# A change to a kernel

A Trainium2 kernel in raw Bass. Each change is traced through the code before it is run; then its result is given, and at the end why.

## The kernel

This version passes the check below. Parts that the changes do not touch are left out, as marked.

~~~python
from contextlib import ExitStack
import numpy as np
import concourse.bass as bass
from concourse import mybir
P = 128
S = 2048
D = 128
H = 16
DK = D // H
NT = S // P
CW = 512
NC = S // CW
TC = CW // P
GH = 4
NG = H // GH
VW = 32
REL = 128
E0, HID0, SH0 = 8, 512, 2
# ... lines 19 to 21 left out
PARTS = 3
QK_ROWS = PARTS * PARTS * DK
EPS = 1e-5
DECAY = 0.01 * 0.01
CLAMP = 10000.0
SCALE = (1.0 / float(np.sqrt(np.float32(DK))), 1.0 / (float(np.sqrt(np.float32(D))) + 1e-8))
# ... lines 28 to 42 left out
SCORE_BUFS = 3
PROB_BUFS = 3
EXP0 = SCORE_BUFS + 1
AV0 = 2 * NGRP
# ... lines 47 to 52 stand in the diff
def adaln_two_layers(nc, t, out):
    with ExitStack() as ctx:
        names = set()
        def sb(name, shape, dt=F32, scope=ctx):
            return scope.enter_context(nc.sbuf_tensor("sb_" + name, shape, dt))
        def sem(name):
            assert name not in names
            names.add(name)
            return ctx.enter_context(nc.semaphore(name))
        ctx.enter_context(nc.allow_non_contiguous_dma(reason="small vectors, one element a partition"))
        ps = ctx.enter_context(nc.psum_tensor("ps", [P, 8, CW], F32))
        x = sb("x", [P, NT, D])
        hT = sb("hT", [P, S])
        ao = sb("ao", [P, NT, D])
        vall = sb("vall", [P, NT, D])
# ... lines 68 to 92 left out
        dup = sb("dup", [P, 2, CW])
# ... lines 94 to 100 left out
        wq1 = sb("wq1", [P, D])
        wk1 = sb("wk1", [P, D])
        wv1 = sb("wv1", [P, D])
        wo1 = sb("wo1", [P, D])
        wdn1 = sb("wdn1", [P, 32])
        wup1 = sb("wup1", [32, 2, D])
# ... lines 107 to 115 left out
        with ExitStack() as a0:
# ... lines 117 to 131 left out
            onehw = sb("onehw", [BIAS_ROWS, S], BF16, scope=a0)
            ktab = sb("ktab", [BIAS_ROWS, H, NT], scope=a0)
            ktab2 = sb("ktab2", [BIAS_ROWS, H, NT], scope=a0)
            with ExitStack() as s0:
                relt = sb("relt", [P, 3, H], scope=s0)
                relf = sb("relf", [H, 2 * REL + 1], scope=s0)
                relsq = sb("relsq", [H, 2 * REL + 1], scope=s0)
                relv = sb("relv", [H, TROW], scope=s0)
                wmod_sb = [sb(f"wmod{L}", [P, 6 * D], scope=s0) for L in range(2)]
                q32_0 = sb("q32_0", [P, 2, 2, CW], scope=s0)
                sq_0 = sb("sq_0", [P, 2, 2, CW], BF16, scope=s0)
                r1_0 = sb("r1_0", [P, 4, CW], scope=s0)
                pp_0 = sb("pp_0", [P, 4, PARTS, CW], BF16, scope=s0)
            with ExitStack() as s0:
                pr0 = sb("pr0", [P, PROB_BUFS, 2, 2, CW], scope=s0)
                tb0 = sb("tb0", [P, 2, GH, BAND], scope=s0)
                ot0 = sb("ot0", [P, CW], scope=s0)
                qst0 = sb("qst0", [P, 2, 1, GH, CW], BF16, scope=s0)
                kst0 = sb("kst0", [P, 2, 1, GH, S], BF16, scope=s0)
                vh0 = sb("vh0", [P, 2, NT, GH, VW], scope=s0)
            with ExitStack() as s0:
                oT_0 = sb("oT_0", [P, 2, CW], scope=s0)
# ... lines 154 to 159 stand in the diff
                g_qt = sb("g_qt", [DK, P], scope=s0)
                g_s = sb("g_s", [P, S], scope=s0)
                g_pt = sb("g_pt", [P, S], scope=s0)
                g_strip = sb("g_strip", [P, STRIP], scope=s0)
                g_tb = sb("g_tb", [P, BAND], scope=s0)
                g_m = sb("g_m", [P, 4], scope=s0)
        with ExitStack() as a1:
# ... lines 167 to 173 left out
            b21 = sb("b21", [E1, M1], scope=a1)
            wc2s = sb("wc2s", [M1 + 1, ENC1], scope=a1)
            wdec = sb("wdec", [P, 2, D], scope=a1)
            bdec = sb("bdec", [P, D], scope=a1)
# ... lines 178 to 194 stand in the diff
                oT_1 = sb("oT_1", [P, 2, CW], scope=s1)
                yT_1 = sb("yT_1", [P, 2, CW], scope=s1)
                sp_e = sb("sp_e", [P, 2, 2, CW], scope=s1)
                contT = sb("contT", [M1 + 1, S], scope=s1)
                wT1 = sb("wT1", [E1, S], scope=s1)
                hbuf1 = sb("hbuf1", [P, E1, CW], scope=s1)
                ymul = sb("ymul", [P, 2, E1, M1], scope=s1)
                eo = sb("eo", [P, 2, TC, M1], scope=s1)
                eoT = sb("eoT", [M1 + 1, 2, CW], scope=s1)
                dec = sb("dec", [P, 2, TC, D], scope=s1)
                fo = sb("fo", [P, NC, TC, D], scope=s1)
            with ExitStack() as s1:
                h_k = sb("h_k", [DK, S], scope=s1)
                h_q = sb("h_q", [DK, S], scope=s1)
                h_qt = sb("h_qt", [DK, P], scope=s1)
                h_s = sb("h_s", [P, S], scope=s1)
                h_m = sb("h_m", [P, S], scope=s1)
                h_r = sb("h_r", [P, S], scope=s1)
                h_pt = sb("h_pt", [P, S], scope=s1)
                h_strip = sb("h_strip", [P, STRIP], scope=s1)
                h_st = sb("h_st", [P, 4], scope=s1)
        q32, sq, oT, yT = (q32_0, q32_1), (sq_0, sq_1), (oT_0, oT_1), (yT_0, yT_1)
        r1, pp = (r1_0, r1_1), (pp_0, pp_1)
        qparts = [nc.dram_tensor(f"qparts{L}", (L + 1, PARTS, PARTS, D, S), BF16, kind="Internal").ap() for L in range(2)]
        kparts = [nc.dram_tensor(f"kparts{L}", (L + 1, H, PARTS, DK, S), BF16, kind="Internal").ap() for L in range(2)]
        qkf = [nc.dram_tensor(f"qkf{L}", (2, D, S), F32, kind="Internal").ap() for L in range(2)]
        relrows = nc.dram_tensor("relrows", (H, P, TROW), F32, kind="Internal").ap()
        ld_x = [sem(f"ld_x{c}") for c in range(NC)]
        ld_mod, ld_att0, ld_rel, ld_att1, ld_ffn0, ld_ffn1 = (sem(n) for n in (
# ... lines 224 to 230 left out
        xn_ready, ln_psum, hT_ready = sem("xn_ready"), sem("ln_psum"), sem("hT_ready")
# ... lines 232 to 235 left out
        qk_psum = sem("qk_psum")
        q32_ready = sem("q32_ready")
        kv_psum, kv_read, lat_psum, lat_ready = sem("kv_psum"), sem("kv_read"), sem("lat_psum"), sem("lat_ready")
        v_psum = [sem(f"v_psum{L}") for L in Ls]
        v_ready = [sem(f"v_ready{L}") for L in Ls]
        w32_ready = sem("w32_ready")
# ... lines 242 to 255 left out
        group_ready = [sem(f"group_ready{L}") for L in Ls]
# ... lines 257 to 282 left out
        h_psum, h_act, y0_psum, y0_read = sem("h_psum"), sem("h_act"), sem("y0_psum"), sem("y0_read")
# ... lines 284 to 308 left out
        def bank(b):
            return ps[:, b, :]
        def tile4(b):
            return ps[:, b, :].rearrange("p (t d) -> p t d", t=TC)
        block = ctx.enter_context(nc.Block())
        @block.sync
        def _(sp):
            def load(dst, src, done):
                sp.dma_start(dst, src).then_inc(done, 16)
# ... lines 318 to 340 left out
            for e in range(E0):
                load(w10[:, e, :], t["L0_ffn_W1"][e], ld_ffn0)
                load(w20[:, e, :, :], t["L0_ffn_W2"][e].rearrange("(k p) d -> p k d", p=P), ld_ffn0)
            for e in range(SH0):
                load(w10[:, E0 + e, :], t["L0_ffn_sW1"][e], ld_ffn0)
                load(w20[:, E0 + e, :, :], t["L0_ffn_sW2"][e].rearrange("(k p) d -> p k d", p=P), ld_ffn0)
            load(b10[:, 0:E0, :], t["L0_ffn_b1"].rearrange("e (k p) -> p e k", p=P), ld_ffn0)
            load(b10[:, E0:, :], t["L0_ffn_sb1"].rearrange("e (k p) -> p e k", p=P), ld_ffn0)
            load(b20[0:E0, :], t["L0_ffn_b2"], ld_ffn0)
# ... lines 350 to 355 stand in the diff
                sp.dma_start(relrows[GH * h4:GH * (h4 + 1)], v).then_inc(relrows_stored, 16)
            def stores(L, c):
                for u in range(2):
                    n = 2 * c + u
                    sp.wait_ge(q32_ready, 2 * NC * L + n + 1)
                    sp.dma_start(qkf[L][u, :, CW * c:CW * (c + 1)], q32[L][:, c % 2, u, :]).then_inc(qkf_st[L][n % 4], 16)
                for u in range(NSPLIT[L]):
                    n = NSPLIT[L] * c + u
                    sp.wait_ge(split_done[L], n + 1)
                    for a in range(PARTS):
                        src = pp[L][:, n % 4, a, :]
                        if u % 2 == 0:
                            dst = qparts[L][u // 2, a, :, :, CW * c:CW * (c + 1)].rearrange("r p n -> p r n")
                            src = src.unsqueeze(1).to_broadcast([P, PARTS, CW])
                        else:
                            dst = kparts[L][u // 2, :, a, :, CW * c:CW * (c + 1)]
                        sp.dma_start(dst, src).then_inc(parts_st[L][n % 4], 16)
            def stack_loads(L, v, u, dst, col0, n, head0, done):
                for hh in range(GH):
                    head = head0 + hh
                    if u == 0:
                        a = qparts[L]
                        src = bass.AP(a.tensor, a.offset + v * PARTS * PARTS * D * S + head * DK * S + col0,
                                      [[D * S, PARTS * PARTS], [S, DK], [1, n]])
                    else:
                        a = kparts[L]
                        src = bass.AP(a.tensor, a.offset + (v * H + head) * PARTS * DK * S + col0,
                                      [[0, PARTS], [S, PARTS * DK], [1, n]])
                    sp.dma_start(dst(hh)[QROW[L]:ROWS[L], :], src).then_inc(done, 16)
            def parts_complete(L):
                for s in range(4):
                    sp.wait_ge(parts_st[L][s], 16 * PARTS * NSPLIT[L] * NC // 4)
                    sp.wait_ge(qkf_st[L][s], 16 * 2 * NC // 4)
            def fast(L):
# ... lines 390 to 398 left out
                def queries(m):
# ... lines 400 to 405 left out
                    if L == 0:
                        src = onehw[:, c0:c0 + CW].unsqueeze(1).to_broadcast([BIAS_ROWS, GH, CW])
# ... lines 408 to 416 left out
            def general(L, k_, q_):
                with sp.Fori(0, H) as h:
                    for u, dst in ((1, k_), (0, q_)):
                        if u == 1:
                            sp.wait_ge(g_fin[L], h * NT + 1)
                        a = bass.AP(qkf[L].tensor, qkf[L].offset + u * D * S + h * (DK * S), [[S, DK], [1, S]])
                        sp.dma_start(dst[:], a).then_inc(g_load[L], 16)
# ... lines 424 to 426 left out
            for c in range(NC):
                stores(0, c)
# ... lines 429 to 431 left out
            sp.wait_ge(flag_ready, 1)
            fv = sp.value_load(flag[0:1, 0:1])
            with sp.If(fv > 0):
# ... lines 435 to 445 stand in the diff
            load(bs2c[:], t["L1_ffn_b_s2c"].rearrange("(p a) -> p a", a=1), ld_ffn1)
            load(wr1[0:M1, :], t["L1_ffn_Wr"], ld_ffn1)
            load(wr1[M1:, :], row("L1_ffn_br", E1, 1), ld_ffn1)
# ... lines 449 to 452 left out
            load(wc2s[0:M1, :], t["L1_ffn_W_c2s"], ld_ffn1)
            load(wc2s[M1:, :], row("L1_ffn_b_c2s", ENC1, 1), ld_ffn1)
            load(wdec[:], t["L1_ffn_W_dec"].rearrange("(a p) d -> p a d", p=P), ld_ffn1)
# ... lines 456 to 463 stand in the diff
            with sp.If(fv > 0):
                fast(1)
            with sp.Else():
# ... lines 467 to 472 left out
        order0 = [E0, E0 + 1] + list(range(E0))
        def y_index(n):
            c, j = divmod(n, len(order0))
            return (E0 + 1) * c + max(j - 1, 0)
# ... lines 477 to 479 left out
        def _(pool):
# ... lines 481 to 485 left out
            def iota(dst, pattern, base, mult):
                return nc.gpsimd.iota(dst, pattern, base, mult, allow_small_or_imprecise_dtypes=True)
            link(nc.gpsimd.memset(ident[:], 0.0))
            link(nc.gpsimd.affine_select(out=ident[:], in_=ident[:], compare_op=ALU.not_equal, fill=1.0, base=0,
# ... lines 490 to 508 left out
            pool.wait_ge(ld_ffn0, 16 * (2 * (E0 + SH0) + 6))
# ... lines 510 to 517 left out
            def fill(L):
                nc.gpsimd.memset(vh[L][:].rearrange("p a k h w -> p (a k h w)"), 0.0).then_inc(vh_filled[L], 1)
                pool.wait_ge(vh_filled[L], 1)
                nc.gpsimd.memset(vh[L][:, :, :, :, DK:DK + 1].rearrange("p a k h w -> p (a k) h w"), 1.0)\
                  .then_inc(vh_filled[L], 1)
            def group(L, g):
                p_ = g % 2
                if L == 0:
                    for hh in range(GH):
                        nc.gpsimd.tensor_copy(
                            kst0[0:BIAS_ROWS, p_, 0, hh, :].rearrange("p (k n) -> p k n", n=P),
                            ktab[:, g * GH + hh, :].unsqueeze(2).to_broadcast([BIAS_ROWS, NT, P]))
                if g == 0:
                    pool.wait_ge(vh_filled[L], 2)
                    pool.wait_ge(v_ready[L], NC)
                nc.gpsimd.tensor_copy(
                    vh[L][:, p_, :, :, 0:DK],
                    vall[:, :, g * (GH * DK):(g + 1) * (GH * DK)].rearrange("p k (h d) -> p k h d", h=GH))\
                  .then_inc(group_ready[L], 1)
            def fast(L):
                for g in range(1, NG):
                    pool.wait_ge(av_done[L], g * NGRP + (AV0 - NGRP))
                    group(L, g)
            def general1():
                iota(h_strip[:], [[-1, STRIP]], (NT - 1) * P, 1).then_inc(g_strip_ready[1], 1)
            fill(0)
            pool.wait_ge(ktab_ready, 1)
            group(0, 0)
            pool.wait_ge(flag_ready, 1)
# ... lines 547 to 557 stand in the diff
        @block.scalar
        def _(act):
            def modcol(L, j):
                return mod[:, L, j:j + 1]
            def ln_out(L, second, c):
                m = NC * ln_pass(L, second) + c
                act.wait_ge(ln_psum, m + 1)
                nc.scalar.activation(hT[:, CW * c:CW * (c + 1)], bank(6), ACT.Identity,
                                     bias=modcol(L, 3 * second), scale=modcol(L, 3 * second + 1)).then_inc(hT_ready, 1)
            def q32_slot(L, c, u):
                n = 2 * c + u
                if n >= 4:
                    act.wait_ge(qkf_st[L][n % 4], 16 * (n // 4))
                    act.wait_ge(split_done[L], NSPLIT[L] * (c - 1))
                    act.wait_ge(nrm_psum, 2 * NC * L + 2 * (c - 1))
                return q32[L][:, c % 2, u, :]
            def square(L, c, u):
                nc.scalar.activation(sq[L][:, c % 2, u, :], q32[L][:, c % 2, u, :], ACT.Square).then_inc(sq_ready, 1)
            def first_part(L, n, src):
                if n >= 4:
                    act.wait_ge(parts_st[L][n % 4], 16 * PARTS * (n // 4))
                nc.scalar.copy(pp[L][:, n % 4, 0, :], src).then_inc(p1_ready[L], 1)
            def second_part(L, n):
                act.wait_ge(r1_ready[L], n + 1)
                nc.scalar.copy(pp[L][:, n % 4, 1, :], r1[L][:, n % 4, :]).then_inc(p2_ready[L], 1)
            def project0(c):
                for u in range(2):
                    act.wait_ge(qk_psum, 2 * c + u + 1)
                    dst = q32_slot(0, c, u)
                    bias, scale = (bqs[:, 0:1], SCALE[0]) if u == 0 else (bqk[:, 1:2], 1.0)
                    nc.scalar.activation(dst, bank(3 * (c % 2) + u), ACT.Identity, bias=bias, scale=scale)\
                      .then_inc(q32_ready, 1)
                    act.wait_ge(q32_ready, 2 * c + u + 1)
                    first_part(0, 2 * c + u, dst)
# ... lines 592 to 617 stand in the diff
                        g = 2 * i + p_
                        nfix = 0
                        for gi, (qc, kb) in enumerate(groups):
                            for pair in range(2):
# ... lines 622 to 632 left out
            def general(L):
                g_row = (g_s, h_s)[L]
                st = (g_m, h_st)[L]
                if L == 1:
# ... lines 637 to 639 left out
                    nc.scalar.activation(h_strip[:], h_strip[:], ACT.Exp, scale=-DECAY).then_inc(g_strip_ready[1], 1)
# ... lines 641 to 651 left out
            def projected(L):
                for c in range(NC):
# ... lines 654 to 656 left out
                    nc.scalar.copy(oT[L][:, c % 2, :], bank(c)).then_inc(oT_ready, 1)
                for c in range(NC):
                    ln_out(L, 1, c)
            act.wait_ge(ld_mod, 16 * 4)
            nc.scalar.activation(cexp[:], ccol[:], ACT.Exp, scale=-1.0).then_inc(silu_exp, 1)
            act.wait_ge(consts, 1)
            nc.scalar.activation(dup[:, 0, :], dup[:, 0, :], ACT.Exp, scale=-DECAY).then_inc(decays, 1)
            nc.scalar.activation(dup[:, 1, :], dup[:, 1, :], ACT.Exp, scale=DECAY).then_inc(decays, 1)
            act.wait_ge(decays, 3)
            nc.scalar.activation(dtri[:], dtri[:], ACT.Exp, scale=2 * DECAY).then_inc(decays, 1)
            act.wait_ge(mod_done, 1)
            act.wait_ge(ld_att0, 16 * 5)
            ln_out(0, 0, 0)
            for c in range(NC):
                if c + 1 < NC:
                    ln_out(0, 0, c + 1)
# ... lines 673 to 677 left out
            act.wait_ge(ld_ffn0, 16 * (2 * (E0 + SH0) + 6))
            for n in range(NC * len(order0)):
                e = order0[n % len(order0)]
                if n >= HB:
                    act.wait_ge(y0_psum, y_index(n - HB) + 1)
                for k in range(KT0):
# ... lines 684 to 694 stand in the diff
            for c in range(NC):
                for a in range(2):
                    act.wait_ge(enc_psum, 2 * c + a + 1)
                    if c >= 2:
                        act.wait_ge(cont_psum, c - 1)
                    nc.scalar.activation(sp_e[:, c % 2, a, :], bank(2 * (c % 2) + a), ACT.Sigmoid,
# ... lines 701 to 703 left out
            def expand1(c):
# ... lines 705 to 707 left out
                nc.scalar.copy(eoT[0:M1, c % 2, :], ps[0:M1, 5, :]).then_inc(eoT_ready, 1)
                for a in range(2):
# ... lines 710 to 712 left out
                    nc.scalar.activation(sp_e[:, c % 2, a, :], bank(6 + a), ACT.Sigmoid).then_inc(exp1_act, 1)
            for c in range(NC):
                if c:
                    act.wait_ge(yy_psum, TC * c)
                for e in range(E1):
                    act.wait_ge(hh_psum, E1 * c + e + 1)
                    nc.scalar.activation(hbuf1[:, e, :], bank((E1 * c + e) % 2), ACT.Relu).then_inc(hh_act, 1)
# ... lines 720 to 723 left out
        def _(pe):
            mm, tr = nc.tensor.matmul, nc.tensor.transpose
            def ln_transpose(L, second, c):
                m = NC * ln_pass(L, second) + c
                pe.wait_ge(xn_ready, m + 1)
                if m:
                    pe.wait_ge(hT_ready, m)
# ... lines 731 to 738 stand in the diff
                        pe.wait_ge(nrm_read, 2 * NC * L + i)
                    mm(bank(7), headones[:], sq[L][:, c % 2, u, :], start=True, stop=True).then_inc(nrm_psum, 1)
            def project0(c):
                b = 3 * (c % 2)
                cols = slice(CW * c, CW * (c + 1))
                pe.wait_ge(hT_ready, c + 1)
                if c >= 2:
                    pe.wait_ge(q32_ready, 2 * (c - 1))
                    pe.wait_ge(v_ready[0], c - 1)
                for u in range(2):
                    mm(bank(b + u), wqkv[:, D * u:D * (u + 1)], hT[:, cols], start=True, stop=True)\
                      .then_inc(qk_psum, 1)
                for k in range(TC):
# ... lines 752 to 775 stand in the diff
            def fast(L):
                def scores(g, p_, i, gi):
                    qc, kb = groups[gi]
                    if gi == 0:
                        pe.wait_ge(k_loaded[L][p_], i * KLOADS[L] + KLOADS[L])
                        pe.wait_ge(group_ready[L], g + 1)
                    if gi % NT == 0:
                        pe.wait_ge(q_loaded[L][qc % 2], g * (2 * QLOADS[L]) + QLOADS[L] * (qc // 2 + 1))
                    for pair in range(2):
# ... lines 785 to 788 left out
                        for hh in range(2):
                            head = 2 * pair + hh
                            for v, lo, hi in ((1, 0, nlo), (0, nlo, CW)):
                                if lo < hi:
                                    last = mm(ps[:, b + hh, lo:hi],
# ... lines 794 to 796 left out
                def values(g, p_, gi):
# ... lines 798 to 801 left out
                    for h in range(GH):
                        last = mm(ps[VW * h:VW * (h + 1), 6 + qc % 2, :], vh[L][:, p_, kb, h, :],
# ... lines 804 to 856 left out
            def projected(L):
# ... lines 858 to 862 left out
                def product(c):
# ... lines 864 to 866 left out
                    mm(bank(4 + c % 2), wo[:], oT[L][:, c % 2, :], start=True, stop=True).then_inc(y_psum, 1)
# ... lines 868 to 911 left out
            ln_transpose(0, 0, 0)
            for c in range(NC):
                if c + 1 < NC:
                    ln_transpose(0, 0, c + 1)
                project0(c)
                norms(0, c)
# ... lines 918 to 920 left out
            pe.wait_ge(ld_ffn0, 16 * (2 * (E0 + SH0) + 6))
            for c in range(NC):
                pe.wait_ge(hT_ready, NC + c + 1)
                for k in range(TC):
                    last = mm(ps[:, 7, E0 * (TC * c + k):E0 * (TC * c + k + 1)],
                              hT[:, CW * c + P * k:CW * c + P * (k + 1)], rw0[:], start=True, stop=True)
                last.then_inc(gate_psum, 1)
            def hidden0(n):
                c, j = divmod(n, len(order0))
                for k in range(KT0):
# ... lines 931 to 933 left out
                    mm(bank(i % 3), w10[:, order0[j], P * k:P * (k + 1)], hT[:, CW * c:CW * (c + 1)],
                       start=True, stop=True).then_inc(h_psum, 1)
            def output0(n):
                c, j = divmod(n, len(order0))
                if j == 0:
# ... lines 939 to 948 stand in the diff
                        terms = [(n - 1, order0[0]), (n, order0[1])]
                    else:
                        terms = [(n, order0[j])]
                    every = [(m, e, q) for m, e in terms for q in range(KT0)]
                    for a, (m, e, q) in enumerate(every):
                        last = mm(dst, hbuf0[:, m % HB, q, toks], w20[:, e, q, :],
                                  start=(j > 1 and a == 0), stop=(a == len(every) - 1))
                last.then_inc(y0_psum, 1)
            hidden0(0)
            hidden0(1)
# ... lines 959 to 975 stand in the diff
            pe.wait_ge(ld_ffn1, 16 * 16)
            def encode(c):
                pe.wait_ge(hT_ready, 3 * NC + c + 1)
                for a in range(2):
                    if c >= 2:
                        pe.wait_ge(enc_act, 2 * (c - 2) + a + 1)
                    mm(bank(2 * (c % 2) + a), wenc[:, P * a:P * (a + 1)], hT[:, CW * c:CW * (c + 1)],
                       start=True, stop=True).then_inc(enc_psum, 1)
            def contract(c):
# ... lines 985 to 987 left out
                for a in range(2):
                    last = mm(ps[0:M1, 4 + c % 2, :], ws2c[:, a, :], sp_e[:, c % 2, a, :], start=(a == 0), stop=(a == 1))
                last.then_inc(cont_psum, 1)
            def route(c):
                pe.wait_ge(cont_ready, c + 1)
                for k in range(TC):
                    last = mm(ps[:, 7, E1 * (TC * c + k):E1 * (TC * c + k + 1)],
# ... lines 995 to 1054 left out
        def _(dve):
# ... lines 1056 to 1061 left out
            def rsqrt(var):
                link(v.tensor_scalar(rs_v[:], var, EPS, None, ALU.add))
                link(v.tensor_single_scalar(rs_i[:], rs_v[:].bitcast(I32), 1, op=ALU.logical_shift_right))
                link(v.tensor_scalar(rs_y[:].bitcast(I32), rs_i[:], -1.0, MAGIC, ALU.mult, ALU.add))
                for _ in range(3):
                    link(v.scalar_tensor_tensor(rs_t[:], rs_y[:], -0.5, rs_y[:], ALU.mult, ALU.mult))
                    link(v.tensor_tensor(rs_t[:], rs_t[:], rs_v[:], ALU.mult))
                    link(v.scalar_tensor_tensor(rs_y[:], rs_t[:], 1.5, rs_y[:], ALU.add, ALU.mult))
# ... lines 1070 to 1077 left out
            def ln(L, second, c):
                m = NC * ln_pass(L, second) + c
                moments(lambda k: x[:, TC * c + k, :], c)
                if m >= 2:
                    dve.wait_ge(ln_psum, m - 1)
                for k in range(TC):
                    last = v.tensor_scalar(xn[:, m % 2, k, :], x[:, TC * c + k, :], meanvar[:, TC * c + k, 0:1],
                                           rs_y[:, k:k + 1], ALU.subtract, ALU.mult)
                last.then_inc(xn_ready, 1)
            def remainder(L, n, src):
                dve.wait_ge(p1_ready[L], n + 1)
                v.tensor_tensor(r1[L][:, n % 4, :], src, pp[L][:, n % 4, 0, :], ALU.subtract).then_inc(r1_ready[L], 1)
            def third_part(L, n):
# ... lines 1091 to 1098 stand in the diff
                for u in range(2):
                    remainder(0, 2 * c + u, q32[0][:, c % 2, u, :])
                dve.wait_ge(v_psum[0], c + 1)
                v.tensor_tensor(vall[:, TC * c:TC * (c + 1), :], tile4(3 * (c % 2) + 2),
                                bvrow[:].unsqueeze(1).to_broadcast([P, TC, D]), ALU.add).then_inc(v_ready[0], 1)
# ... lines 1104 to 1127 stand in the diff
                if L == 1:
                    link(v.memset(pm[:, 1:2], 0.0))
                link(v.scalar_tensor_tensor(pm[:, 0:1], pm[:, 2:3], 1.0 / SCORE_LIMIT ** 2, pm[:, 3:4], ALU.mult, ALU.mult))
# ... lines 1131 to 1138 stand in the diff
                def fix(g, p_, gi):
                    qc, kb = groups[gi]
                    f = fix_of(L, qc, kb)
                    if not f:
                        return
                    for pair in range(2):
# ... lines 1145 to 1153 left out
                        v.tensor_tensor(s_, s_, other, (ALU.add, ALU.mult)[L]).then_inc(fixed[L], 1)
                def copy_out(g, qc):
                    dve.wait_ge(av_done[L], g * NGRP + (AV0 + NT * (qc + 1)))
                    v.tensor_copy(ot[L][:], bank(6 + qc % 2)).then_inc(acc_copied[L], 1)
                def normalise(g, qc):
                    acc = ps[:, 6 + qc % 2, :].rearrange("p (t h w) -> p t h w", t=TC, h=GH)
# ... lines 1160 to 1163 left out
                    dst = ao[:, TC * qc:TC * (qc + 1), bass.ds(g * (GH * DK), GH * DK)]
                    v.tensor_tensor(dst.rearrange("p t (h d) -> p t h d", h=GH), acc[:, :, :, 0:DK],
                                    o_.unsqueeze(3).to_broadcast([P, TC, GH, DK]), ALU.mult).then_inc(acc_free[L], 1)
# ... lines 1167 to 1237 left out
            def projected(L):
# ... lines 1239 to 1248 left out
                def add(c):
                    dve.wait_ge(yback_psum, NC * L + c + 1)
                    xc = x[:, TC * c:TC * (c + 1), :]
                    v.tensor_tensor(xc, xc, tile4(c), ALU.add).then_inc(x_added, 1)
# ... lines 1253 to 1270 left out
            def place(L):
# ... lines 1272 to 1278 left out
                v.tensor_tensor(wgt[:, :, 0:8], eq1[:], eq2[:], ALU.add).then_inc(w_ready, 1)
            def copy_weights(L, n, dst):
                for c in range(NC):
                    dve.wait_ge(wT_psum, NC * L + c + 1)
                    v.tensor_copy(dst[:, CW * c:CW * (c + 1)], ps[0:n, 6 + c % 2, :]).then_inc(wT_ready, 1)
# ... lines 1284 to 1306 left out
            v.tensor_scalar(bqs[:], bqk[:, 0:1], SCALE[0], None, ALU.mult).then_inc(mod_done, 1)
# ... lines 1308 to 1316 left out
            def bias_rows():
# ... lines 1318 to 1338 left out
                v.tensor_tensor(ktab[:], ktab[:], ktab2[:], ALU.add).then_inc(ktab_ready, 1)
            for c in range(NC):
                if c + 1 < NC:
                    dve.wait_ge(ld_x[c + 1], 16)
                    ln(0, 0, c + 1)
# ... lines 1344 to 1350 left out
            link(v.tensor_tensor(gts[:], ps[:, 7, 0:NT * E0].rearrange("p (a b) -> p a b", b=E0),
                                 rb0[:].unsqueeze(1).to_broadcast([P, NT, E0]), ALU.add))
# ... lines 1353 to 1355 left out
            link(v.tensor_scalar(gsm[:, :, 0], gsm[:, :, 1], 1.0, None, ALU.add))
# ... lines 1357 to 1359 left out
            copy_weights(0, E0 + SH0, wT0)
            for c in range(NC):
                for j in range(1, len(order0)):
                    n = len(order0) * c + j
                    y = y_index(n)
                    dve.wait_ge(y0_psum, y + 1)
                    if y:
# ... lines 1367 to 1386 stand in the diff
            link(v.memset(contT[M1:, :], 1.0))
            link(v.memset(eoT[M1:, :, :], 1.0))
            dve.wait_ge(ld_ffn1, 16 * 16)
            for c in range(NC):
                dve.wait_ge(cont_psum, c + 1)
                v.tensor_scalar(contT[0:M1, CW * c:CW * (c + 1)], ps[0:M1, 4 + c % 2, :], bs2c[:, 0:1], None, ALU.add)\
# ... lines 1393 to 1395 left out
            link(v.tensor_tensor(x[:], x[:], lnbr[:].unsqueeze(1).to_broadcast([P, NT, D]), ALU.add))
# ... lines 1397 to 1403 left out
            link(v.tensor_reduce(gsm[:, :, 1], gts[:], AX, ALU.add))
# ... lines 1405 to 1407 left out
            link(v.tensor_tensor(gsm[:, :, 0], mx8[:, :, 0], mx8[:, :, 1], ALU.add))
# ... lines 1409 to 1413 left out
            def gather1(c):
# ... lines 1415 to 1425 left out
                v.tensor_tensor(eo[:, c % 2, :, :], eo[:, c % 2, :, :],
                                ps[:, 4, 0:TC * M1].rearrange("p (t m) -> p t m", t=TC), ALU.add).then_inc(eo_ready, 1)
            def finish1(c):
# ... lines 1429 to 1439 left out
                v.tensor_tensor(fo[:, c, :, :], d_, x[:, TC * c:TC * (c + 1), :], ALU.add).then_inc(fo_ready, 1)
# ... lines 1441 to 1458 left out
~~~

## The check

Each version is built for the chip and then run in the instruction-level simulator with its race detector on. The run must end, and the outputs must be finite and agree with the reference within bounds. A version can fail by a data race, a semaphore race, a deadlock, NaN or inf, wrong values, a read of memory that it has not written, or a refusal by the build. The simulator fills memory that was never written with NaN and refuses most reads of bytes that still belong to an earlier tile.

## Change 1, to the kernel above

~~~diff
--- before.py
+++ after.py
@@ -47,6 +47,7 @@
 ACC0 = 2
 GEN0 = 1
 TURN_AT, COPY_AT, NORM_AT = 4, 2, 6
+J1 = 3
 HB = 3
 def last_use(k, bufs, n):
     return k - bufs if k >= bufs else max(j for j in range(n) if j % bufs == k) - n
@@ -154,6 +155,13 @@
                 yT_0 = sb("yT_0", [P, 2, CW], scope=s0)
                 hbuf0 = sb("hbuf0", [P, HB, KT0, CW], scope=s0)
                 wT0 = sb("wT0", [E0 + SH0, S], scope=s0)
+                q32_1 = sb("q32_1", [P, 2, 2, CW], scope=s0)
+                sq_1 = sb("sq_1", [P, 2, 2, CW], BF16, scope=s0)
+                lat = sb("lat", [32, 2, CW], scope=s0)
+                w32 = sb("w32", [P, 4, CW], scope=s0)
+                r1_1 = sb("r1_1", [P, 4, CW], scope=s0)
+                pp_1 = sb("pp_1", [P, 4, PARTS, CW], BF16, scope=s0)
+                kv32 = sb("kv32", [P, 2, CW], scope=s0)
             with ExitStack() as s0:
                 g_k = sb("g_k", [DK, S], scope=s0)
                 g_q = sb("g_q", [DK, S], scope=s0)
@@ -178,17 +186,9 @@
             lngr = sb("lngr", [P, D], scope=a1)
             lnbr = sb("lnbr", [P, D], scope=a1)
             with ExitStack() as s1:
-                q32_1 = sb("q32_1", [P, 2, 2, CW], scope=s1)
-                sq_1 = sb("sq_1", [P, 2, 2, CW], BF16, scope=s1)
-                lat = sb("lat", [32, 2, CW], scope=s1)
-                w32 = sb("w32", [P, 4, CW], scope=s1)
-                r1_1 = sb("r1_1", [P, 4, CW], scope=s1)
-                pp_1 = sb("pp_1", [P, 4, PARTS, CW], BF16, scope=s1)
-                kv32 = sb("kv32", [P, 2, CW], scope=s1)
-            with ExitStack() as s1:
+                vh1 = sb("vh1", [P, 2, NT, GH, VW], scope=s1)
                 kst1 = sb("kst1", [P, 2, 2, GH, S], BF16, scope=s1)
                 qst1 = sb("qst1", [P, 2, 2, GH, CW], BF16, scope=s1)
-                vh1 = sb("vh1", [P, 2, NT, GH, VW], scope=s1)
                 pr1 = sb("pr1", [P, PROB_BUFS, 2, 2, CW], scope=s1)
                 ot1 = sb("ot1", [P, CW], scope=s1)
             with ExitStack() as s1:
@@ -350,6 +350,10 @@
             load(b20[E0:, :], t["L0_ffn_sb2"], ld_ffn0)
             load(rw0[:], t["L0_ffn_rW"], ld_ffn0)
             load(rb0[:], row("L0_ffn_rb", E0), ld_ffn0)
+            for dst, name in ((wq1, "Wq"), (wk1, "Wk"), (wv1, "Wv"), (wo1, "Wo"), (wdn1, "W_down_kv")):
+                load(dst[:], t[f"L1_attn_{name}"], ld_att1)
+            load(wup1[:, 0, :], t["L1_attn_W_up_k"], ld_att1)
+            load(wup1[:, 1, :], t["L1_attn_W_up_v"], ld_att1)
             sp.wait_ge(relv_ready, 1)
             for h4 in range(NG):
                 v = relv[GH * h4:GH * (h4 + 1), :].unsqueeze(1).to_broadcast([GH, P, TROW])
@@ -435,11 +439,9 @@
                 fast(0)
             with sp.Else():
                 general(0, g_k, g_q)
+            for c in range(NC - 1):
+                stores(1, c)
             sp.wait_ge(y0_read, NC * (E0 + 1))
-            for dst, name in ((wq1, "Wq"), (wk1, "Wk"), (wv1, "Wv"), (wo1, "Wo"), (wdn1, "W_down_kv")):
-                load(dst[:], t[f"L1_attn_{name}"], ld_att1)
-            load(wup1[:, 0, :], t["L1_attn_W_up_k"], ld_att1)
-            load(wup1[:, 1, :], t["L1_attn_W_up_v"], ld_att1)
             load(wenc[:], t["L1_ffn_W_enc"], ld_ffn1)
             load(benc[:], t["L1_ffn_b_enc"].rearrange("(a p) -> p a", p=P), ld_ffn1)
             load(ws2c[:], t["L1_ffn_W_s2c"].rearrange("(a p) m -> p a m", p=P), ld_ffn1)
@@ -456,8 +458,7 @@
             load(bdec[:], row("L1_ffn_b_dec", D), ld_ffn1)
             load(lngr[:], row("L1_ffn_ln_g", D), ld_ffn1)
             load(lnbr[:], row("L1_ffn_ln_b", D), ld_ffn1)
-            for c in range(NC):
-                stores(1, c)
+            stores(1, NC - 1)
             parts_complete(1)
             sp.wait_ge(flag_ready, 1 + 1)
             fv = sp.value_load(flag[0:1, 1:2])
@@ -547,11 +548,12 @@
             fv = pool.value_load(flag[0:1, 0:1])
             with pool.If(fv > 0):
                 fast(0)
+            pool.wait_ge(y0_read, NC * (E0 + 1))
+            fill(1)
+            group(1, 0)
             pool.wait_ge(flag_ready, 1 + 1)
             fv = pool.value_load(flag[0:1, 1:2])
             with pool.If(fv > 0):
-                fill(1)
-                group(1, 0)
                 fast(1)
             with pool.Else():
                 general1()
@@ -592,26 +594,32 @@
                     square(0, c, u)
                 for u in range(2):
                     second_part(0, 2 * c + u)
-            def project1(c):
-                b = 3 * (c % 2)
-                act.wait_ge(qk_psum, 2 * NC + 2 * c + 1)
-                dst = q32_slot(1, c, 0)
-                nc.scalar.activation(dst, bank(b), ACT.Copy, scale=SCALE[1]).then_inc(q32_ready, 1)
-                act.wait_ge(kv_psum, c + 1)
-                nc.scalar.copy(kv32[:, c % 2, :], bank(b + 1)).then_inc(kv_read, 1)
-                act.wait_ge(lat_psum, c + 1)
-                nc.scalar.copy(lat[:, c % 2, :], ps[0:32, b + 2, :]).then_inc(lat_ready, 1)
-                act.wait_ge(qk_psum, 2 * NC + 2 * c + 2)
-                dst = q32_slot(1, c, 1)
-                nc.scalar.copy(dst, bank(b + 1)).then_inc(q32_ready, 1)
-                act.wait_ge(q32_ready, 2 * NC + 2 * c + 2)
-                for u in range(2):
-                    square(1, c, u)
-                for n in range(4 * c, 4 * c + 4):
-                    act.wait_ge(w32_ready, n + 1)
-                    first_part(1, n, w32[:, n % 4, :])
-                for n in range(4 * c, 4 * c + 4):
-                    second_part(1, n)
+            def layer1_step(j, c):
+                if j == 0:
+                    ln_out(1, 0, c)
+                elif j == 1:
+                    act.wait_ge(qk_psum, 2 * NC + 2 * c + 1)
+                    dst = q32_slot(1, c, 0)
+                    nc.scalar.activation(dst, bank(5), ACT.Copy, scale=SCALE[1]).then_inc(q32_ready, 1)
+                    act.wait_ge(kv_psum, c + 1)
+                    nc.scalar.copy(kv32[:, c % 2, :], bank(6)).then_inc(kv_read, 1)
+                elif j == 2:
+                    act.wait_ge(lat_psum, c + 1)
+                    nc.scalar.copy(lat[:, c % 2, :], ps[0:32, 5, :]).then_inc(lat_ready, 1)
+                elif j == 3:
+                    act.wait_ge(qk_psum, 2 * NC + 2 * c + 2)
+                    dst = q32_slot(1, c, 1)
+                    nc.scalar.copy(dst, bank(6)).then_inc(q32_ready, 1)
+                    act.wait_ge(q32_ready, 2 * NC + 2 * c + 2)
+                    for u in range(2):
+                        square(1, c, u)
+                elif j == 5:
+                    for n in range(4 * c, 4 * c + 4):
+                        act.wait_ge(w32_ready, n + 1)
+                        first_part(1, n, w32[:, n % 4, :])
+                elif j == 6:
+                    for n in range(4 * c, 4 * c + 4):
+                        second_part(1, n)
             def fast(L):
                 with act.Fori(0, NG // 2) as i:
                     for p_ in range(2):
@@ -684,11 +692,11 @@
                     act.wait_ge(h_psum, KT0 * n + k + 1)
                     nc.scalar.activation(hbuf0[:, n % HB, k, :], bank((KT0 * n + k) % 3), ACT.Gelu,
                                          bias=b10[:, e, k:k + 1]).then_inc(h_act, 1)
-            ln_out(1, 0, 0)
-            for c in range(NC):
-                if c + 1 < NC:
-                    ln_out(1, 0, c + 1)
-                project1(c)
+                c, j = divmod(n, len(order0))
+                if c and j >= J1:
+                    layer1_step(j - J1, c - 1)
+            for j in range(7):
+                layer1_step(j, NC - 1)
             attend(1)
             projected(1)
             act.wait_ge(ld_ffn1, 16 * 16)
@@ -731,8 +739,8 @@
                 for k in range(TC):
                     last = tr(ps[:, 6, P * k:P * (k + 1)], xn[:, m % 2, k, :], ident[:])
                 last.then_inc(ln_psum, 1)
-            def norms(L, c):
-                for u in range(2):
+            def norms(L, c, us=range(2)):
+                for u in us:
                     i = 2 * c + u
                     pe.wait_ge(sq_ready, 2 * NC * L + i + 1)
                     if i:
@@ -752,24 +760,32 @@
                     last = mm(ps[:, b + 2, P * k:P * (k + 1)], hT[:, CW * c + P * k:CW * c + P * (k + 1)],
                               wqkv[:, 2 * D:3 * D], start=True, stop=True)
                 last.then_inc(v_psum[0], 1)
-            def project1(c):
-                b = 3 * (c % 2)
-                cols = slice(CW * c, CW * (c + 1))
-                pe.wait_ge(hT_ready, 2 * NC + c + 1)
-                if c >= 2:
-                    pe.wait_ge(q32_ready, 2 * NC + 2 * (c - 1))
-                    pe.wait_ge(v_ready[1], c - 1)
-                mm(bank(b), wq1[:], hT[:, cols], start=True, stop=True).then_inc(qk_psum, 1)
-                mm(bank(b + 1), wk1[:], hT[:, cols], start=True, stop=False)
-                mm(bank(b + 1), wv1[:], hT[:, cols], start=False, stop=True).then_inc(kv_psum, 1)
-                pe.wait_ge(kv_read, c + 1)
-                mm(ps[0:32, b + 2, :], wdn1[:], kv32[:, c % 2, :], start=True, stop=True).then_inc(lat_psum, 1)
-                pe.wait_ge(lat_ready, c + 1)
-                mm(bank(b + 1), wup1[:, 0, :], lat[:, c % 2, :], start=True, stop=True).then_inc(qk_psum, 1)
-                for k in range(TC):
-                    last = mm(ps[:, b + 2, P * k:P * (k + 1)], lat[:, c % 2, P * k:P * (k + 1)],
-                              wup1[:, 1, :], start=True, stop=True)
-                last.then_inc(v_psum[1], 1)
+            def layer1_step(j, c):
+                if j == 0:
+                    if c:
+                        pe.wait_ge(q32_ready, 2 * NC + 2 * c)
+                    ln_transpose(1, 0, c)
+                elif j == 1:
+                    cols = slice(CW * c, CW * (c + 1))
+                    pe.wait_ge(hT_ready, 2 * NC + c + 1)
+                    if c:
+                        pe.wait_ge(v_ready[1], c)
+                    mm(bank(5), wq1[:], hT[:, cols], start=True, stop=True).then_inc(qk_psum, 1)
+                    mm(bank(6), wk1[:], hT[:, cols], start=True, stop=False)
+                    mm(bank(6), wv1[:], hT[:, cols], start=False, stop=True).then_inc(kv_psum, 1)
+                elif j == 2:
+                    pe.wait_ge(kv_read, c + 1)
+                    pe.wait_ge(q32_ready, 2 * NC + 2 * c + 1)
+                    mm(ps[0:32, 5, :], wdn1[:], kv32[:, c % 2, :], start=True, stop=True).then_inc(lat_psum, 1)
+                elif j == 3:
+                    pe.wait_ge(lat_ready, c + 1)
+                    mm(bank(6), wup1[:, 0, :], lat[:, c % 2, :], start=True, stop=True).then_inc(qk_psum, 1)
+                    for k in range(TC):
+                        last = mm(ps[:, 5, P * k:P * (k + 1)], lat[:, c % 2, P * k:P * (k + 1)],
+                                  wup1[:, 1, :], start=True, stop=True)
+                    last.then_inc(v_psum[1], 1)
+                elif j in (5, 6):
+                    norms(1, c, [j - 5])
             def decide(L):
                 pe.wait_ge(pm_ready, L + 1)
                 tr(ps[0:1, 7, 0:P], pm[:, 0:1], ident[:]).then_inc(pmT_psum, 1)
@@ -939,10 +955,10 @@
                     return
                 y = y_index(n)
                 pe.wait_ge(h_act, KT0 * (n + 1))
-                if y >= 3:
-                    pe.wait_ge(y0_read, y - 2)
+                if y >= 2:
+                    pe.wait_ge(y0_read, y - 1)
                 for k in range(TC):
-                    dst = ps[:, 3 + y % 3, P * k:P * (k + 1)]
+                    dst = ps[:, 3 + y % 2, P * k:P * (k + 1)]
                     toks = slice(P * k, P * (k + 1))
                     if j == 1:
                         mm(dst, wT0[:, CW * c + P * k:CW * c + P * (k + 1)], b20[:], start=True, stop=False)
@@ -959,17 +975,16 @@
             turn_weights(0, E0 + SH0, wT0)
             pe.wait_ge(wT_ready, NC)
             pe.wait_ge(gb_folded, 1)
+            pe.wait_ge(ld_att1, 16 * 7)
             for n in range(2, NC * len(order0)):
                 hidden0(n)
                 output0(n - 1)
+                c, j = divmod(n, len(order0))
+                if c and j >= J1:
+                    layer1_step(j - J1, c - 1)
             output0(NC * len(order0) - 1)
-            pe.wait_ge(ld_att1, 16 * 7)
-            ln_transpose(1, 0, 0)
-            for c in range(NC):
-                if c + 1 < NC:
-                    ln_transpose(1, 0, c + 1)
-                project1(c)
-                norms(1, c)
+            for j in range(7):
+                layer1_step(j, NC - 1)
             decide(1)
             attend(1)
             projected(1)
@@ -1091,8 +1106,8 @@
                 dve.wait_ge(p2_ready[L], n + 1)
                 v.tensor_tensor(pp[L][:, n % 4, 2, :], r1[L][:, n % 4, :], pp[L][:, n % 4, 1, :], ALU.subtract)\
                  .then_inc(split_done[L], 1)
-            def norm_max(L, c):
-                for u in range(2):
+            def norm_max(L, c, us=range(2)):
+                for u in us:
                     dve.wait_ge(nrm_psum, 2 * NC * L + 2 * c + u + 1)
                     v.tensor_reduce(nmx[:, L, u, c:c + 1], bank(7), AX, ALU.max).then_inc(nrm_read, 1)
             def project0(c):
@@ -1104,24 +1119,31 @@
                 for u in range(2):
                     third_part(0, 2 * c + u)
                 norm_max(0, c)
-            def project1(c):
-                far = DECAY * (CW * c - S // 2)
-                for n in range(4 * c, 4 * c + 4):
-                    u, d = n % 2, (n // 2) % 2
-                    if d == 0:
-                        dve.wait_ge(q32_ready, 2 * NC + 2 * c + u + 1)
-                    sign = d ^ u
-                    v.scalar_tensor_tensor(w32[:, n % 4, :], q32[1][:, c % 2, u, :],
-                                           float(np.exp(far if sign else -far)), dup[:, sign, :],
-                                           ALU.mult, ALU.mult).then_inc(w32_ready, 1)
-                dve.wait_ge(w32_ready, 4 * c + 4)
-                for n in range(4 * c, 4 * c + 4):
-                    remainder(1, n, w32[:, n % 4, :])
-                dve.wait_ge(v_psum[1], c + 1)
-                v.tensor_copy(vall[:, TC * c:TC * (c + 1), :], tile4(3 * (c % 2) + 2)).then_inc(v_ready[1], 1)
-                for n in range(4 * c, 4 * c + 4):
-                    third_part(1, n)
-                norm_max(1, c)
+            def layer1_step(j, c):
+                four = range(4 * c, 4 * c + 4)
+                if j == -1:
+                    ln(1, 0, c)
+                elif j == 4:
+                    far = DECAY * (CW * c - S // 2)
+                    for n in four:
+                        u, d = n % 2, (n // 2) % 2
+                        if d == 0:
+                            dve.wait_ge(q32_ready, 2 * NC + 2 * c + u + 1)
+                        sign = d ^ u
+                        v.scalar_tensor_tensor(w32[:, n % 4, :], q32[1][:, c % 2, u, :],
+                                               float(np.exp(far if sign else -far)), dup[:, sign, :],
+                                               ALU.mult, ALU.mult).then_inc(w32_ready, 1)
+                    dve.wait_ge(v_psum[1], c + 1)
+                    v.tensor_copy(vall[:, TC * c:TC * (c + 1), :], tile4(5)).then_inc(v_ready[1], 1)
+                elif j == 5:
+                    dve.wait_ge(w32_ready, 4 * c + 4)
+                    for n in four:
+                        remainder(1, n, w32[:, n % 4, :])
+                    norm_max(1, c, [0])
+                elif j == 6:
+                    for n in four:
+                        third_part(1, n)
+                    norm_max(1, c, [1])
             def decide(L):
                 dve.wait_ge(nrm_read, 2 * NC * L + 2 * NC)
                 link(v.tensor_reduce(pm[:, 2:4], nmx[:, L, :, :], AX, ALU.max))
@@ -1131,8 +1153,7 @@
                 v.tensor_tensor(pm[:, 0:1], pm[:, 0:1], pm[:, 1:2], ALU.max).then_inc(pm_ready, 1)
                 dve.wait_ge(pmT_psum, L + 1)
                 link(v.tensor_reduce(flagf[0:1, L:L + 1], ps[0:1, 7, 0:P], AX, ALU.max))
-                if L == 0:
-                    dve.wait_ge(group_ready[0], 1)
+                dve.wait_ge(group_ready[L], 1)
                 v.tensor_single_scalar(flag[0:1, L:L + 1], flagf[0:1, L:L + 1], 1.0, op=ALU.is_le)\
                  .then_inc(flag_ready, 1)
             def fast(L):
@@ -1367,20 +1388,21 @@
                         dve.wait_ge(y0_read, y)
                     if j == 1:
                         xc = x[:, TC * c:TC * (c + 1), :]
-                        last = v.tensor_tensor(xc, xc, tile4(3 + y % 3), ALU.add)
+                        last = v.tensor_tensor(xc, xc, tile4(3 + y % 2), ALU.add)
                     else:
                         e = order0[j]
                         for k in range(TC):
                             xt = x[:, TC * c + k, :]
-                            last = v.scalar_tensor_tensor(xt, ps[:, 3 + y % 3, P * k:P * (k + 1)],
+                            last = v.scalar_tensor_tensor(xt, ps[:, 3 + y % 2, P * k:P * (k + 1)],
                                                           wgt[:, TC * c + k, e:e + 1], xt, ALU.mult, ALU.add)
                     last.then_inc(y0_read, 1)
+                    if c and j >= J1 - 1:
+                        if j == J1 - 1:
+                            dve.wait_ge(y0_read, y_index(len(order0) * c))
+                        layer1_step(j - J1, c - 1)
             dve.wait_ge(y0_read, NC * (E0 + 1))
-            ln(1, 0, 0)
-            for c in range(NC):
-                if c + 1 < NC:
-                    ln(1, 0, c + 1)
-                project1(c)
+            for j in range(-1, 7):
+                layer1_step(j, NC - 1)
             decide(1)
             attend(1)
             projected(1)
~~~

### Trace

1. Hunks in diff order.
- `J1 = 3` is a new constant.
- `q32_1, sq_1, lat, w32, r1_1, pp_1, kv32` move from an `a1` scope into the `a0` scope behind `oT_0, yT_0, hbuf0, wT0`.
- `vh1` becomes the first tensor of its `s1` scope.
- SP: the seven `ld_att1` loads move early. `stores(1, 0..2)` go before the `y0_read` wait, and `stores(1, 3)` goes after the `ld_ffn1` loads.
- Pool: `fill(1)` and `group(1, 0)` leave the If, behind a wait for `y0_read` 36.
- ACT, PE, DVE: `project1` becomes `layer1_step`, using banks 5, 6, 7 and woven into the layer 0 expert loop.
- PE and DVE: y0 banks go from `3 + y % 3` to `3 + y % 2`; the wait becomes `y0_read >= y - 1`.
- `norms` and `norm_max` take `us`. `decide` waits `group_ready[L]` for both layers.

2. Space. The first four tensors of the FFN scope take 4096+4096+24576+8192 = 40960 B, taking KT0 as 4. The moved ones take 8192+4096+4096+8192+8192+12288+4096 = 49152 B, for a sum of 90112 B. The sibling attention scope holds 24576+2048+8192+32768+16384 = 83968 B plus `tb0` at 32*BAND bytes. BAND is left out; any BAND above 192 keeps the sibling larger. A band spanning a 512-column chunk would be well above that. The whole total cannot be formed.

3. Does an early write in `a1` land on live layer 1 buffers? `q32_1` begins 40960 B past the fixed `a0` tensors. Those include `w10` and `w20` at about 20 KiB each and `onehw` at 4096 B, so it begins near 88 KB or later. The early writes are the `ld_ffn1` loads and `vh1` (16384 B), directly after the small `a1` weights. The sizes of lines 167 to 173 are left out, but their operands are small layer 1 FFN weights. They land on `w10`, `w20` and possibly `hbuf0`, whose last readers precede y0_psum 36 and hence `y0_read` 36. Both SP and Pool wait for that.

4. Later overlays. `kst1` (65536 B) reaches over `q32_1`. SP loads it after `parts_complete(1)` and `flag_ready` 2, and that flag follows every DVE read. `pr1` is written only after scores that need `k_loaded`, so it too follows the store DMAs. In the general branch `h_strip` starts 49664 B into its scope, written by Pool on the flag alone. With about 16 KB for the strip it ends below the moved buffers. `h_k` covers `vh1`, and `dve.wait_ge(group_ready[L], 1)` puts Pool's `vh1` writes before the flag.

5. PSUM banks. Hidden uses `i % 3`, banks 0 to 2; outputs use 3 and 4; layer 1 uses 5, 6, 7. For y=2 (bank 3) PE waits y0_read 1, so y=0 has been read; y=35 waits 34, so y=33 has been read. The initial bank 6 and 7 readers, the weight copies, end before `pe.wait_ge(wT_ready, NC)`.

6. Bank 6 in one chunk.
- The transpose waits q32_ready 8+2c, so ACT has read the previous k.
- The kv matmul waits hT_ready 8+c+1, so `ln_out` has read it.
- The up-projection comes after `kv_read` c+1, waited on in step 2.

Bank 5:
- The q matmul waits v_ready c.
- The latent waits q32_ready 8+2c+1.
- The v matmuls wait lat_ready c+1.

Bank 7: norm i waits nrm_read 8+i. For i=0 there is no wait, and the last readers are those of step 5.

7. hT. At n=13 (c=1, j=3) ACT rewrites hT columns of chunk 0. `ln_out` waits ln_psum 9, which PE raises after hidden0(0..13), and PE matmuls complete in program order. All chunk 0 reads have therefore ended. hidden0(14) reads chunk 1, a disjoint range.

8. x and LN. DVE at n=12 (c=1, j=2) handles y_index(12)=10, then waits y0_read 9, which covers y 0..8, all of chunk 0. It runs `ln(1, 0, 0)`: m=8, waits ln_psum 7, already reached. At n=32 the wait is 27, again exact. The tail waits 36 before c=3.

9. Could the weave deadlock? At n PE runs hidden0(n), output0(n-1), step(j-3). DVE's turn n needs output0(n), which PE issues at n+1. PE step 0 at n=13 needs xn_ready 9 from DVE turn 12. That turn needs output0(12), issued just before it. Good. Its h_act 52 comes from ACT's gelu(12), before ACT's blocking step at 13. hidden0(13) at k=3 needs roughly h_act 53; gelu(13) precedes the ACT step. The exact wait is in lines left out.

10. Middle trips for chunk 0.
- n=14: PE needs hT_ready 9 from ACT turn 13.
- n=15: PE needs kv_read and q32_ready from ACT turn 14.
- n=16: PE needs lat_ready from ACT turn 15, and ACT at 16 needs that PE step.
- n=17: DVE makes w32 and copies bank 5.
- n=18: ACT needs w32_ready from DVE turn 17, which needs output0(17), issued by PE at 18 ahead of its step. DVE at 18 needs p1_ready and norm 0, both from turn 18.
- n=19: PE norm 1 needs nrm_read 9 from DVE turn 18, whose output0(18) is issued earlier in PE turn 19. ACT needs r1_ready from the same DVE turn.
- DVE turn 19 waits for output0(19), which PE issues at n=20 once ACT has gone on.

No cycle appears.

11. Last trips. After n=39 PE issues output0(39), then steps 0..6 for c=3. DVE runs -1..6 and ACT 0..6. PE step 6 waits nrm_read 15 from DVE step 5, which needs ACT step 5, fed by DVE step 4. PE's norm 0 is issued before it blocks. This ends.

12. SP against slots. For c=2, `q32_slot` waits qkf_st[1][0] 16 and split_done 4, and `first_part` waits parts_st at 48 per slot; SP serves qkf_st and parts_st from `stores(1, 0)`, now ahead of its y0_read wait. Had it remained behind, ACT would stall. Chunk 3 waits qkf_st[1][2] 16 (chunk 1) and parts_st 144 (chunks 0..2), all covered by the loop to NC-1. `stores(1, 3)` is awaited only by SP itself.

13. Slot reuse. w32 slot n%4 is rewritten at the next DVE step 4, after DVE waited p1_ready for its ACT readers. r1 is rewritten after p2_ready. `pp_1` part 0 waits parts_st, and parts 1 and 2 follow through r1_ready and p2_ready. sq_1 is protected by nrm_psum 8+2(c-1). kv32 and lat alternate by c%2, and ACT has waited on later PE increments. The same-engine w32 read waits w32_ready 4c+4.

14. hbuf0 and ACT. gelu(13) waits y0_psum y_index(10)+1 = 10, from output0(11), issued by PE at n=12. It does not depend on ACT 13.

15. Pool. `fill(1)` waits y0_read 36; `group(1, 0)` waits vh_filled 2 and v_ready 4. DVE raises v_ready before `decide(1)`, so the new group_ready[1] wait is met with no circle. Pool `fast` starts at g=1, so group 0 is not doubled. vall for layer 1 is rewritten after layer 0 attention consumed it.

16. Weights. `wq1` to `wup1` sit in the outermost scope, so early loading overwrites nothing; seven loads match `16 * 7`, waited before the loop. Operands keep legal engines: DVE and ACT read PSUM, Pool touches SBUF only.

17. Weighing: no fault was found. The riskiest new access is ACT's rewrite of hT and the bank 6 sharing inside the expert loop, closed by `act.wait_ge(ln_psum, m + 1)` and `pe.wait_ge(q32_ready, 2 * NC + 2 * c)`. What remains is unseen sizes and the left-out hidden0 wait. The forecast is a pass.

Verdict before the run: it passes the check (chance of passing: 86 in 100).

### Result

The version passed the check.

## Why change 1 passed

A near version deadlocked:

~~~text
DeadlockException: Deadlock detected!
simulate(): machine quiescent with 33 timeline(s) still parked — deadlock:
  core 0 I-11990: parked on SemWait { wait: SyncWait { sync_type: semaphore, id: 235, ant_name: Some("y0_psum"), wait_mode: sem_ge_imm, wait_value: Some(17), wait_reg: None }, receive_overhead_ns: 11 }
  core 0 I-2483: parked on SemWait { wait: SyncWait { sync_type: semaphore, id: 233, ant_name: Some("h_psum"), wait_mode: sem_ge_imm, wait_value: Some(77), wait_reg: None }, receive_overhead_ns: 8 }
[cut]
~~~

From that version to this one:

~~~diff
--- before.py
+++ after.py
@@ -740,6 +740,6 @@
                     last = tr(ps[:, 6, P * k:P * (k + 1)], xn[:, m % 2, k, :], ident[:])
                 last.then_inc(ln_psum, 1)
-            def norms(L, c):
-                for u in range(2):
+            def norms(L, c, us=range(2)):
+                for u in us:
                     i = 2 * c + u
                     pe.wait_ge(sq_ready, 2 * NC * L + i + 1)
@@ -785,6 +785,6 @@
                                   wup1[:, 1, :], start=True, stop=True)
                     last.then_inc(v_psum[1], 1)
-                elif j == 5:
-                    norms(1, c)
+                elif j in (5, 6):
+                    norms(1, c, [j - 5])
             def decide(L):
                 pe.wait_ge(pm_ready, L + 1)
@@ -1107,6 +1107,6 @@
                 v.tensor_tensor(pp[L][:, n % 4, 2, :], r1[L][:, n % 4, :], pp[L][:, n % 4, 1, :], ALU.subtract)\
                  .then_inc(split_done[L], 1)
-            def norm_max(L, c):
-                for u in range(2):
+            def norm_max(L, c, us=range(2)):
+                for u in us:
                     dve.wait_ge(nrm_psum, 2 * NC * L + 2 * c + u + 1)
                     v.tensor_reduce(nmx[:, L, u, c:c + 1], bank(7), AX, ALU.max).then_inc(nrm_read, 1)
@@ -1140,8 +1140,9 @@
                     for n in four:
                         remainder(1, n, w32[:, n % 4, :])
+                    norm_max(1, c, [0])
                 elif j == 6:
                     for n in four:
                         third_part(1, n)
-                    norm_max(1, c)
+                    norm_max(1, c, [1])
             def decide(L):
                 dve.wait_ge(nrm_read, 2 * NC * L + 2 * NC)
~~~

The easiest place to break was bank 7, which two norms of a chunk share. On PE the second norm waits for DVE's read of the first, by `pe.wait_ge(nrm_read, 2 * NC * L + i)`. In the weave, PE issues `output0(n - 1)` and then its step. DVE runs its step of turn n only after the value of `output0(n)` has arrived, and PE issues that at n+1. PE may therefore wait in one turn only for DVE work of an earlier turn.

For chunk 0, step 5 falls at n=18 and step 6 at n=19. `elif j in (5, 6): norms(1, c, [j - 5])` puts norm 1 in PE turn 19, after `output0(18)`. That product raises y0_psum to 17, DVE enters turn 18, and `norm_max(1, c, [0])` raises nrm_read to the 9 that norm 1 awaits.

The near version issued both norms in PE turn 18 and reduced both in DVE turn 19. PE would wait for nrm_read 9 with `output0(18)` unissued. The message fits: a wait for y0_psum 17 is DVE's at n=18, and h_psum 77 is ACT's first h_psum wait at n=19 (4*19+1). PE's own wait is in the cut part of the message; the printed code puts it at nrm_read 9 in turn 18. The deciding rule comes from the code: each engine's stream blocks at its wait. The two printed waits agree with that cycle. The chip was not run.

The trace in hindsight. Step 10 decided it: it put norm 1 in PE turn 19, behind `output0(18)`, and took nrm_read 9 from DVE turn 18, exactly what the near version lacked. Step 11 recounts the tail correctly, with nrm_read 15.

Step 12 is false at "For c=2" with "parts_st at 48 per slot": `16 * PARTS * (n // 4)` gives 96 for n = 8 to 11; 48 is chunk 1's value. The stores of chunks 0 and 1 supply it, so the conclusion stands. Step 4 is inexact at "`h_k` covers `vh1`": `h_k` takes 8192 B and `vh1` 16384 B, so `h_q` overlaps the second half. SP loads both after the flag, so the same wait protects them.

Steps 2 and 3 rested on the left-out BAND and weight sizes, step 4 on STRIP, step 9 on the unseen wait in `hidden0`. The pass settles space and that wait for the simulated input; it does not show that both branches of the flag ran.

To carry over. When a producer-consumer pair that shares one PSUM bank is woven into another loop, write down for each turn which engine's output frees the other, and check that no engine waits in a turn for work that needs its own next turn.
